# Pacing of the embedding gathers on the GpSimd queue in the bilinear tower

A Trainium2 kernel in raw Bass, reviewed for correctness before it was run.

## The reference

~~~python
import numpy as np
import jax
import jax.numpy as jnp
def _softmax(x, axis=-1):
    return jax.nn.softmax(x, axis=axis)
def _gelu(x):
    return jax.nn.gelu(x, approximate=True)
def _silu(x):
    return jax.nn.silu(x)
def _sigmoid(x):
    return jax.nn.sigmoid(x)
def _layernorm(x, axis=-1, eps=1e-05):
    m = jnp.mean(x, axis=axis, keepdims=True)
    v = jnp.var(x, axis=axis, keepdims=True)
    return (x - m) / jnp.sqrt(v + eps)
def _scatter_add(tgt, idx, src, axis=0):
    return tgt.at[idx].add(src)
def _segment_sum(src, seg, n):
    return jax.ops.segment_sum(src, seg, n)
kernel_name = 'mk_dlrm_tower_d1_rec_r8_b513ad'
def setup_inputs(seed: int=0):
    np.random.seed(seed)
    _w = jnp.asarray
    def _rec_inputs():
        import jax
        import jax.numpy as jnp
        _tk = jax.random.key(seed)
        dense_ctx = jax.random.normal(jax.random.fold_in(_tk, 190), (2048, 16), jnp.float32)
        ids = jnp.stack([jax.random.randint(jax.random.fold_in(_tk, 200 + f), (2048,), 0, v, jnp.int32) for f, v in enumerate([125000, 125000, 125000, 1000, 1000, 1250, 1250, 12500, 1250, 12500, 1250, 1250, 1250, 1250, 1000, 1000, 12500, 12500, 12500, 1000, 1250, 1250, 12500, 1250, 1250, 1000, 12500, 1250, 1250, 1000, 1000, 1000, 1000, 1000, 1250, 1250, 1000, 1000, 1250, 1000])], axis=1)
        tbl_0 = 0.05 * jax.random.normal(jax.random.fold_in(_tk, 500 + 0), (125000, 64), jnp.float32)
        tbl_1 = 0.05 * jax.random.normal(jax.random.fold_in(_tk, 500 + 1), (125000, 64), jnp.float32)
        tbl_2 = 0.05 * jax.random.normal(jax.random.fold_in(_tk, 500 + 2), (125000, 64), jnp.float32)
        tbl_3 = 0.05 * jax.random.normal(jax.random.fold_in(_tk, 500 + 3), (1000, 64), jnp.float32)
        tbl_4 = 0.05 * jax.random.normal(jax.random.fold_in(_tk, 500 + 4), (1000, 64), jnp.float32)
        tbl_5 = 0.05 * jax.random.normal(jax.random.fold_in(_tk, 500 + 5), (1250, 64), jnp.float32)
        tbl_6 = 0.05 * jax.random.normal(jax.random.fold_in(_tk, 500 + 6), (1250, 64), jnp.float32)
        tbl_7 = 0.05 * jax.random.normal(jax.random.fold_in(_tk, 500 + 7), (12500, 64), jnp.float32)
        tbl_8 = 0.05 * jax.random.normal(jax.random.fold_in(_tk, 500 + 8), (1250, 64), jnp.float32)
        tbl_9 = 0.05 * jax.random.normal(jax.random.fold_in(_tk, 500 + 9), (12500, 64), jnp.float32)
        tbl_10 = 0.05 * jax.random.normal(jax.random.fold_in(_tk, 500 + 10), (1250, 64), jnp.float32)
        tbl_11 = 0.05 * jax.random.normal(jax.random.fold_in(_tk, 500 + 11), (1250, 64), jnp.float32)
        tbl_12 = 0.05 * jax.random.normal(jax.random.fold_in(_tk, 500 + 12), (1250, 64), jnp.float32)
        tbl_13 = 0.05 * jax.random.normal(jax.random.fold_in(_tk, 500 + 13), (1250, 64), jnp.float32)
        tbl_14 = 0.05 * jax.random.normal(jax.random.fold_in(_tk, 500 + 14), (1000, 64), jnp.float32)
        tbl_15 = 0.05 * jax.random.normal(jax.random.fold_in(_tk, 500 + 15), (1000, 64), jnp.float32)
        tbl_16 = 0.05 * jax.random.normal(jax.random.fold_in(_tk, 500 + 16), (12500, 64), jnp.float32)
        tbl_17 = 0.05 * jax.random.normal(jax.random.fold_in(_tk, 500 + 17), (12500, 64), jnp.float32)
        tbl_18 = 0.05 * jax.random.normal(jax.random.fold_in(_tk, 500 + 18), (12500, 64), jnp.float32)
        tbl_19 = 0.05 * jax.random.normal(jax.random.fold_in(_tk, 500 + 19), (1000, 64), jnp.float32)
        tbl_20 = 0.05 * jax.random.normal(jax.random.fold_in(_tk, 500 + 20), (1250, 64), jnp.float32)
        tbl_21 = 0.05 * jax.random.normal(jax.random.fold_in(_tk, 500 + 21), (1250, 64), jnp.float32)
        tbl_22 = 0.05 * jax.random.normal(jax.random.fold_in(_tk, 500 + 22), (12500, 64), jnp.float32)
        tbl_23 = 0.05 * jax.random.normal(jax.random.fold_in(_tk, 500 + 23), (1250, 64), jnp.float32)
        tbl_24 = 0.05 * jax.random.normal(jax.random.fold_in(_tk, 500 + 24), (1250, 64), jnp.float32)
        tbl_25 = 0.05 * jax.random.normal(jax.random.fold_in(_tk, 500 + 25), (1000, 64), jnp.float32)
        tbl_26 = 0.05 * jax.random.normal(jax.random.fold_in(_tk, 500 + 26), (12500, 64), jnp.float32)
        tbl_27 = 0.05 * jax.random.normal(jax.random.fold_in(_tk, 500 + 27), (1250, 64), jnp.float32)
        tbl_28 = 0.05 * jax.random.normal(jax.random.fold_in(_tk, 500 + 28), (1250, 64), jnp.float32)
        tbl_29 = 0.05 * jax.random.normal(jax.random.fold_in(_tk, 500 + 29), (1000, 64), jnp.float32)
        tbl_30 = 0.05 * jax.random.normal(jax.random.fold_in(_tk, 500 + 30), (1000, 64), jnp.float32)
        tbl_31 = 0.05 * jax.random.normal(jax.random.fold_in(_tk, 500 + 31), (1000, 64), jnp.float32)
        tbl_32 = 0.05 * jax.random.normal(jax.random.fold_in(_tk, 500 + 32), (1000, 64), jnp.float32)
        tbl_33 = 0.05 * jax.random.normal(jax.random.fold_in(_tk, 500 + 33), (1000, 64), jnp.float32)
        tbl_34 = 0.05 * jax.random.normal(jax.random.fold_in(_tk, 500 + 34), (1250, 64), jnp.float32)
        tbl_35 = 0.05 * jax.random.normal(jax.random.fold_in(_tk, 500 + 35), (1250, 64), jnp.float32)
        tbl_36 = 0.05 * jax.random.normal(jax.random.fold_in(_tk, 500 + 36), (1000, 64), jnp.float32)
        tbl_37 = 0.05 * jax.random.normal(jax.random.fold_in(_tk, 500 + 37), (1000, 64), jnp.float32)
        tbl_38 = 0.05 * jax.random.normal(jax.random.fold_in(_tk, 500 + 38), (1250, 64), jnp.float32)
        tbl_39 = 0.05 * jax.random.normal(jax.random.fold_in(_tk, 500 + 39), (1000, 64), jnp.float32)
        _rk = jax.random.fold_in(_tk, 7)
        W_top1 = 0.0354441 * jax.random.normal(jax.random.fold_in(_tk, 801), (796, 512), jnp.float32)
        W_top2 = 0.0441942 * jax.random.normal(jax.random.fold_in(_tk, 802), (512, 256), jnp.float32)
        W_top3 = 0.0625 * jax.random.normal(jax.random.fold_in(_tk, 803), (256, 1), jnp.float32)
        b_top1 = jnp.zeros((512,), jnp.float32)
        b_top2 = jnp.zeros((256,), jnp.float32)
        return (dense_ctx, ids, tbl_0, tbl_1, tbl_2, tbl_3, tbl_4, tbl_5, tbl_6, tbl_7, tbl_8, tbl_9, tbl_10, tbl_11, tbl_12, tbl_13, tbl_14, tbl_15, tbl_16, tbl_17, tbl_18, tbl_19, tbl_20, tbl_21, tbl_22, tbl_23, tbl_24, tbl_25, tbl_26, tbl_27, tbl_28, tbl_29, tbl_30, tbl_31, tbl_32, tbl_33, tbl_34, tbl_35, tbl_36, tbl_37, tbl_38, tbl_39, W_top1, b_top1, W_top2, b_top2, W_top3)
    dense_ctx, ids, tbl_0, tbl_1, tbl_2, tbl_3, tbl_4, tbl_5, tbl_6, tbl_7, tbl_8, tbl_9, tbl_10, tbl_11, tbl_12, tbl_13, tbl_14, tbl_15, tbl_16, tbl_17, tbl_18, tbl_19, tbl_20, tbl_21, tbl_22, tbl_23, tbl_24, tbl_25, tbl_26, tbl_27, tbl_28, tbl_29, tbl_30, tbl_31, tbl_32, tbl_33, tbl_34, tbl_35, tbl_36, tbl_37, tbl_38, tbl_39, W_top1, b_top1, W_top2, b_top2, W_top3 = _rec_inputs()
    def _L0_rec_setup():
        import jax, jax.numpy as jnp
        import numpy as np
        B, N, E = (1024, 40, 64)
        P = N * (N - 1) // 2
        def _pair_indices(n):
            row, col = ([], [])
            for i in range(n - 1):
                for j in range(i + 1, n):
                    row.append(i)
                    col.append(j)
            return (np.asarray(row), np.asarray(col))
        key = jax.random.key(seed)
        k1, k2 = jax.random.split(key)
        inputs = jax.random.normal(k1, (B, N, E), dtype=jnp.float32)
        std = float(np.sqrt(2.0 / (E + E)))
        param = jax.random.normal(k2, (E, P, E), dtype=jnp.float32) * std
        return {'inputs': inputs, 'param': param}
    _L0_rec_all = _L0_rec_setup()
    _L0_rec_in = {k: v for k, v in _L0_rec_all.items() if k in ('param',)}
    del _L0_rec_all
    return {'dense_ctx': dense_ctx, 'ids': ids, 'tbl_0': tbl_0, 'tbl_1': tbl_1, 'tbl_2': tbl_2, 'tbl_3': tbl_3, 'tbl_4': tbl_4, 'tbl_5': tbl_5, 'tbl_6': tbl_6, 'tbl_7': tbl_7, 'tbl_8': tbl_8, 'tbl_9': tbl_9, 'tbl_10': tbl_10, 'tbl_11': tbl_11, 'tbl_12': tbl_12, 'tbl_13': tbl_13, 'tbl_14': tbl_14, 'tbl_15': tbl_15, 'tbl_16': tbl_16, 'tbl_17': tbl_17, 'tbl_18': tbl_18, 'tbl_19': tbl_19, 'tbl_20': tbl_20, 'tbl_21': tbl_21, 'tbl_22': tbl_22, 'tbl_23': tbl_23, 'tbl_24': tbl_24, 'tbl_25': tbl_25, 'tbl_26': tbl_26, 'tbl_27': tbl_27, 'tbl_28': tbl_28, 'tbl_29': tbl_29, 'tbl_30': tbl_30, 'tbl_31': tbl_31, 'tbl_32': tbl_32, 'tbl_33': tbl_33, 'tbl_34': tbl_34, 'tbl_35': tbl_35, 'tbl_36': tbl_36, 'tbl_37': tbl_37, 'tbl_38': tbl_38, 'tbl_39': tbl_39, 'W_top1': W_top1, 'b_top1': b_top1, 'W_top2': W_top2, 'b_top2': b_top2, 'W_top3': W_top3, 'L0_rec_param': _L0_rec_in['param']}
def reference(dense_ctx, ids, tbl_0, tbl_1, tbl_2, tbl_3, tbl_4, tbl_5, tbl_6, tbl_7, tbl_8, tbl_9, tbl_10, tbl_11, tbl_12, tbl_13, tbl_14, tbl_15, tbl_16, tbl_17, tbl_18, tbl_19, tbl_20, tbl_21, tbl_22, tbl_23, tbl_24, tbl_25, tbl_26, tbl_27, tbl_28, tbl_29, tbl_30, tbl_31, tbl_32, tbl_33, tbl_34, tbl_35, tbl_36, tbl_37, tbl_38, tbl_39, W_top1, b_top1, W_top2, b_top2, W_top3, L0_rec_param):
    import jax
    import jax.numpy as jnp
    def _L0_rec_ref(inputs, param):
        import jax, jax.numpy as jnp
        import numpy as np
        B, N, E = (1024, 40, 64)
        P = N * (N - 1) // 2
        def _pair_indices(n):
            row, col = ([], [])
            for i in range(n - 1):
                for j in range(i + 1, n):
                    row.append(i)
                    col.append(j)
            return (np.asarray(row), np.asarray(col))
        n = inputs.shape[1]
        rowidx, colidx = _pair_indices(n)
        p = inputs[:, rowidx]
        q = inputs[:, colidx]
        out = jnp.einsum('bie,fie,bif->bi', p, param, q)
        return out[:, None, :]
    e = jnp.stack([tbl_0[ids[:, 0]], tbl_1[ids[:, 1]], tbl_2[ids[:, 2]], tbl_3[ids[:, 3]], tbl_4[ids[:, 4]], tbl_5[ids[:, 5]], tbl_6[ids[:, 6]], tbl_7[ids[:, 7]], tbl_8[ids[:, 8]], tbl_9[ids[:, 9]], tbl_10[ids[:, 10]], tbl_11[ids[:, 11]], tbl_12[ids[:, 12]], tbl_13[ids[:, 13]], tbl_14[ids[:, 14]], tbl_15[ids[:, 15]], tbl_16[ids[:, 16]], tbl_17[ids[:, 17]], tbl_18[ids[:, 18]], tbl_19[ids[:, 19]], tbl_20[ids[:, 20]], tbl_21[ids[:, 21]], tbl_22[ids[:, 22]], tbl_23[ids[:, 23]], tbl_24[ids[:, 24]], tbl_25[ids[:, 25]], tbl_26[ids[:, 26]], tbl_27[ids[:, 27]], tbl_28[ids[:, 28]], tbl_29[ids[:, 29]], tbl_30[ids[:, 30]], tbl_31[ids[:, 31]], tbl_32[ids[:, 32]], tbl_33[ids[:, 33]], tbl_34[ids[:, 34]], tbl_35[ids[:, 35]], tbl_36[ids[:, 36]], tbl_37[ids[:, 37]], tbl_38[ids[:, 38]], tbl_39[ids[:, 39]]], axis=1)
    z = _L0_rec_ref(e, L0_rec_param)
    z = z.reshape(z.shape[0], -1)
    h = jnp.concatenate([z, dense_ctx], axis=1)
    h = jnp.maximum(h @ W_top1 + b_top1, 0.0)
    h = jnp.maximum(h @ W_top2 + b_top2, 0.0)
    y = h @ W_top3
    return y
_drawn_inputs = setup_inputs
def setup_inputs(seed=0):
    import zlib
    import numpy as np
    out = dict(_drawn_inputs(seed))
    spreads = {'b_top1': (0.0, 0.1), 'b_top2': (0.0, 0.1)}
    factors = {}
    for name, (base, spread) in spreads.items():
        noise = np.random.default_rng([zlib.crc32(name.encode()), seed]).standard_normal(out[name].shape)
        drawn = base * np.exp(spread * noise) if base else spread * noise
        out[name] = jnp.asarray(drawn.astype(out[name].dtype))
    for name, factor in factors.items():
        out[name] = (out[name] * factor).astype(out[name].dtype)
    return out
~~~

## The kernel before

This version passed the check below.

Parts that the change does not touch are left out, as marked.

~~~python
from contextlib import ExitStack
import concourse.bass as bass
from concourse import mybir
F32 = mybir.dt.float32
I32 = mybir.dt.int32
U16 = mybir.dt.uint16
ALU = mybir.AluOpType
ACT = mybir.ActivationFunctionType
AX = mybir.AxisListType
P = 128
E = 64
FIELDS = 40
BATCH = 2048
DENSE = 16
H1, H2 = 512, 256
TILES = FIELDS // 2
NB = 512
CHUNKS = BATCH // NB
BT = NB // P
FIXED = 4
ONE_HOT = (4, 5, 6, 7, 8)
APART = [(m, k) for m in range(FIXED, TILES) for k in range(FIXED, m + m % 2)]
INSIDE = [(m, k) for m in range(FIXED) for k in range(m + m % 2)]
ACROSS = [(m, k) for m in ONE_HOT for k in range(FIXED)]
UNITS = APART + INSIDE + ACROSS
BLOCKS = [(u, jj) for u, (m, k) in enumerate(UNITS) for jj in ((0, 1) if k < m else (0,))]
BLOCKS_OF = [[b for b, (v, _) in enumerate(BLOCKS) if v == u] for u in range(len(UNITS))]
WIDES = [(m, t) for m in range(FIXED, TILES) for t in range(BT)]
NW = BT * (TILES - FIXED)
WIDE_PAIRS = 4 * FIXED
ALL_TILES = CHUNKS * TILES
IDX = FIELDS * BT
PIECE = 6
W_SLOTS = 6
G_SLOTS = 3
PLANE_SLOTS = 2
RING = 7
PROD_SLOTS = 12
WIDE_SLOTS = 4
REDUCE_LAG = 4
COLS = 4
SUMS = 2 * COLS
Z_FIRSTS = [[0, 8, 16, 24, 30, 38]] + [[0, 7, 13, 19, 25, 33]] * (CHUNKS - 1)
ZS = [len(first) - 1 for first in Z_FIRSTS]
PARTS = 2
ZT = 7
Z_SLOTS = ZT + 3
DENSE_TILE = (3, 3, 3, 3)
DENSE_PART = DENSE // COLS
DENSE_AT = [[32 * i + 2 * SUMS // COLS * (first[t + 1] - first[t]) for i in range(COLS)]
            for first, t in zip(Z_FIRSTS, DENSE_TILE)]
SMALL = (3, 4, 14, 15, 19, 25, 29, 30, 31, 32)
OTHERS = [f for f in range(FIELDS) if f not in SMALL]
FIELD_AT = OTHERS[:2 * ONE_HOT[0]] + list(SMALL) + OTHERS[2 * ONE_HOT[0]:]
HOT_P, HOT_J, HOT_SPLIT = 125, 8, 112
HOT_AT = {0: (4, 5), 2: (6,), 10: (7,), 21: (8,)}
FIRST_TILES = [4, 5, 0, 6, 1, 7, 2, 8, 3]
IDX_AFTER = 0
KH1, KH2 = H1 // P, H2 // P
STEPS = KH1 + KH2 + 1
FIRST_TURNED = 9
TURN_AHEAD = 16
TILE_AHEAD = [26, 32, 29, 7, 15, 6, 2, 7, 8, 6, 9, 10, 12, 11, 5, 7, 20, 2, 22, 25]
STEP_AT = [None, [17, 24, 42, 50, 62, 66, 87], [36, 55, 90, 105, 128, 141, 167], [36, 55, 91, 105, 128, 141, 167]]
TURN_LAG = 11
GROUP_LAG = ([7, 2, 8, 6, 7, 3, 5, 7, 5, 7, 4, 4, 4, 4, 5, 5, 9, 5, 5, 5, 6, 6, 5, 7, 6, 6, 6, 7, 8, 8, 7, 7, 7, 7, 7, 8, 6, 7], [7, 6, 5, 3, 7, 5, 5, 8, 7, 6, 6, 6, 4, 4, 4, 6, 6, 5, 4, 6, 6, 7, 8, 8, 7, 6, 6, 5, 5, 3, 3, 3, 7])
BEHIND_LAST = 8
VECTOR_SUMS = [None, [3, 2, 0, 2, 1, 2, 0], [2, 1, 2, 2, 1, 1, 2], [2, 3, 3, 2, 2, 1, 1]]
VECTOR_TOO = [None, [(20, 60, 4)], [], []]
BY_ROW = [0.2, 0.7, 0, 0]
def pair(i, j):
    return i * FIELDS - i * (i + 1) // 2 + j - i - 1
def order(c):
# ... lines 74 to 76 left out
    if c == 0:
        for n in range(len(FIRST_TILES)):
            items += [item for item in units if set(reads(UNITS[item[1]])) <= set(FIRST_TILES[:n + 1]) and item not in items]
        rest = wides[BT * (ONE_HOT[-1] + 1 - FIXED):]
        late = [item for item in units[:len(APART)] if item not in items]
    else:
# ... lines 83 to 86 left out
    for i, (_, v) in enumerate(rest):
        m, t = WIDES[v]
        evenly = (len(late) - BEHIND_LAST) * i / (len(rest) - 1)
        by_row = row_first[m] + (row_first[m + 1] - row_first[m]) * t / BT
        place = max(at, round(BY_ROW[c] * by_row + (1 - BY_ROW[c]) * evenly))
        items += late[at:place] + [("wide", v)]
# ... lines 93 to 97 left out
ORDERS = [order(c) for c in range(CHUNKS)]
NI = len(ORDERS[0])
ITEMS = [(c, kind, i) for c in range(CHUNKS) for kind, i in ORDERS[c]]
ALL_ITEMS = len(ITEMS)
PLACE = {item: n for n, item in enumerate(ITEMS)}
UNIT_ORDER = [[i for kind, i in ORDERS[c] if kind == "unit"] for c in range(CHUNKS)]
WIDE_ORDER = [[i for kind, i in ORDERS[c] if kind == "wide"] for c in range(CHUNKS)]
U_NUMBER = {own: n for n, own in enumerate((c, u) for c in range(CHUNKS) for u in UNIT_ORDER[c])}
ALL_UNITS = list(U_NUMBER)
W_NUMBER = {own: n for n, own in enumerate((c, v) for c in range(CHUNKS) for v in WIDE_ORDER[c])}
ALL_WIDES = list(W_NUMBER)
BLOCK_ORDER = [[b for u in UNIT_ORDER[c] for b in BLOCKS_OF[u]] for c in range(CHUNKS)]
GROUPS_IN = [first[-1] for first in Z_FIRSTS]
GROUP_FIRSTS = [[min(SUMS * g, len(BLOCK_ORDER[c])) for g in range(GROUPS_IN[c] + 1)] for c in range(CHUNKS)]
ALL_GROUPS = [(c, g) for c in range(CHUNKS) for g in range(GROUPS_IN[c])]
GROUP_NUMBER = {own: n for n, own in enumerate(ALL_GROUPS)}
# ... lines 114 to 119 left out
FIRST_OF = {}
# ... lines 121 to 153 left out
COLUMNS, WEIGHT_PLACE, PIECES = weight_plan()
MLP_BEHIND = 2 * W_SLOTS
IDX_BEHIND = {c: 2 + W_SLOTS + min(WEIGHT_PLACE[c - 1, kind, i][0] for kind, i in ORDERS[c - 1]) for c in range(2, CHUNKS)}
# ... lines 157 to 179 left out
LAST_WIDE = {}
# ... lines 181 to 183 left out
ALL_TURNS = list(dict.fromkeys(sorted(LAST_WIDE, key=lambda own: PLACE[own[0], "wide", LAST_WIDE[own]])))
TURN_NUMBER = {own: n for n, own in enumerate(ALL_TURNS)}
# ... lines 186 to 192 left out
BY_VECTOR = {}
# ... lines 194 to 200 left out
BY_VECTOR = dict(sorted(BY_VECTOR.items(), key=lambda own: (own[1], PLACE[own[0][0], "wide", own[0][1]])))
BY_VECTOR_AT = {}
# ... lines 203 to 232 left out
PREP_AT = {}
# ... lines 234 to 239 left out
TILE_ORDER = FIRST_TILES + list(range(len(FIRST_TILES), ALL_TILES))
T_NUMBER = {tile: n for n, tile in enumerate(TILE_ORDER)}
PE_NUMBER = {tile: n for n, tile in enumerate(t for t in TILE_ORDER if not by_dma(t))}
DMA_TILES = [tile for tile in TILE_ORDER if by_dma(tile)]
DMA_NUMBER = {tile: n for n, tile in enumerate(DMA_TILES)}
GATHERED = [tile for tile in range(ALL_TILES) if tile not in ONE_HOT]
TILES_AT = {}
for _t in TILE_ORDER:
    TILES_AT.setdefault(prep_at(_t), []).append(_t)
STEPS_AT = {(_c + 1) * NI + STEP_AT[_c + 1][_s]: (_c, _s) for _c in range(CHUNKS - 1) for _s in range(STEPS)}
TURNS_AT = {turn_at(_i): _i for _i in range(len(ALL_TURNS))}
Z_ORDER = [item for _, item in sorted(
    [(group_at(GROUP_NUMBER[c, Z_FIRSTS[c][t + 1] - 1]) + 0.5, (c, t)) for c in range(CHUNKS) for t in range(ZS[c])]
    + [(turn_at(i) if turn_at(i) < ALL_ITEMS else 2 * ALL_ITEMS + i, (c, ZT - PARTS + h)) for i, (c, h) in enumerate(ALL_TURNS)])]
Z_NUMBER = {item: n for n, item in enumerate(Z_ORDER)}
# ... lines 255 to 259 left out
        takers += [("tile", t) for t in TILES_AT.get(n, ()) if not by_dma(t)]
        if n in STEPS_AT:
            c, s = STEPS_AT[n]
            takers.append(("step", c * STEPS + s))
        if n in TURNS_AT:
            takers.append(("turn", TURNS_AT[n]))
        takers += [("item", n)] * 2
    takers.append(("step", (CHUNKS - 1) * STEPS))
    takers += [("turn", i) for i in range(len(ALL_TURNS)) if turn_at(i) >= ALL_ITEMS]
    takers += [("step", (CHUNKS - 1) * STEPS + s) for s in range(1, STEPS)]
    banks, before, owner = {}, {}, [None] * RING
    for i, taker in enumerate(takers):
        banks.setdefault(taker, []).append(i % RING)
        before.setdefault(taker, []).append(owner[i % RING])
        owner[i % RING] = taker
    return banks, before
BANKS, BEFORE = bank_plan()
def tile_waits():
    waits, most = {}, 0
    for n, item in enumerate(ITEMS):
        need = max(T_NUMBER[item[0] * TILES + m] for m in tiles_of(item)) + 1
        if need > most:
            waits[n] = most = need
    return waits
TILE_WAITS = tile_waits()
def bilinear_tower(nc, tables, idx, hot_ids, dense_t, weights, w1z, b1c, w2p, b2c, w3c, out):
    with ExitStack() as ctx:
        def sb(name, shape, dt=F32):
            return ctx.enter_context(nc.sbuf_tensor(name, shape, dt))
        def ps(name, shape):
            return ctx.enter_context(nc.psum_tensor(name, shape, F32))
        def sem(name):
            return ctx.enter_context(nc.semaphore(name))
        idx_now = sb("idx_now", [P, 2, IDX], I32)
        rows = sb("rows", [P, 2 * FIXED + G_SLOTS, BT * 2 * E])
        words = sb("words", [P, 2, BT * P], U16)
        planes = sb("planes", [P, PLANE_SLOTS, 2, NB], U16)
        e_t = sb("e_t", [P, TILES, NB])
        w = sb("w", [P, W_SLOTS, PIECE * P])
        prod = sb("prod", [P, PROD_SLOTS, 2, NB])
        wide_prod = sb("wide_prod", [P, WIDE_SLOTS, 2, NB])
        z_b = sb("z_b", [P, PARTS, BT, P])
        z_t = sb("z_t", [P, Z_SLOTS, NB])
        w1 = sb("w1", [P, ZT * H1])
        w2 = sb("w2", [P, KH1, H2])
        w3 = sb("w3", [P, KH2, 32])
        b1 = sb("b1", [P, KH1])
        b2 = sb("b2", [P, KH2])
        h1 = sb("h1", [P, KH1, NB])
        h2 = sb("h2", [P, KH2, NB])
        ident = sb("ident", [P, P])
        strip = sb("strip", [P, 62])
        first_row = sb("first_row", [P, 1], I32)
        first_row_f = sb("first_row_f", [P, 1])
        y = h1[:, 0, 0:P]
        hot_table = [z_t[0:HOT_P, q, :] for q in range(len(SMALL))]
        hot_idx = [(w1[:, NB * q:NB * q + NB] if q < ZT else h1[:, q - ZT, :]).bitcast(I32) for q in range(len(SMALL))]
        hot = [wide_prod[0:HOT_P, q // 2, q % 2, :] for q in range(2 * WIDE_SLOTS)]
        ring = ps("ring", [P, RING, NB])
        z_ps = ps("z_ps", [P, NB])
        consts = sem("consts")
        strip_written = sem("strip_written")
        idx_in = sem("idx_in")
        mlp_in = sem("mlp_in")
        gathered = [sem(f"gathered{i}") for i in range(2 * FIXED + G_SLOTS)]
        w_in = [sem(f"w_in{i}") for i in range(W_SLOTS)]
        dense_in = sem("dense_in")
        hot_in = [sem(f"hot_in{i}") for i in range(len(ONE_HOT))]
        hot_ready = sem("hot_ready")
        hot_used = sem("hot_used")
        rows_known = sem("rows_known")
        transposed = sem("transposed")
        words_turned = sem("words_turned")
        planes_in = [sem(f"planes_in{i}") for i in range(PLANE_SLOTS)]
        e_ready = sem("e_ready")
        t_ready = sem("t_ready")
        t_free = sem("t_free")
        summed = sem("summed")
        reduced_s = sem("reduced_s")
        reduced_v = sem("reduced_v")
        turned = sem("turned")
        z_copied = sem("z_copied")
        step_ps = sem("step_ps")
        step_done = sem("step_done")
        y_out = sem("y_out")
        block = ctx.enter_context(nc.Block())
        def wait_reduced(engine, wides):
            by_vector = sum(own in BY_VECTOR for own in ALL_WIDES[:wides])
            if by_vector:
                engine.wait_ge(reduced_v, by_vector)
            if wides > by_vector:
                engine.wait_ge(reduced_s, wides - by_vector)
        def wait_turned(engine, c, v):
            before = TURN_NUMBER.get((c - 1, part_of(v)))
            if before is not None:
                engine.wait_ge(turned, before + 1)
        def fields(tiles, slots, t):
            if by_dma(tiles[0]):
                return rows[:, slots, :].rearrange("p k (f t e) -> p k f t e", f=2, t=BT)[:, :, :, t, :]
            return rows[:, slots, :].rearrange("p k (t f e) -> p k t f e", f=2, t=BT)[:, :, t, :, :]
        @block.sync
        def _(sp):
            def load(piece):
                slot = piece % W_SLOTS
                start, n, _ = PIECES[piece]
                sp.dma_start(w[:, slot, :n * P], weights[:, start * P:(start + n) * P]).then_inc(w_in[slot], 16)
            def load_w1(layout, t):
                sp.dma_start(w1[:, t * H1:t * H1 + H1],
                             w1z[:, (layout * ZT + t) * H1:(layout * ZT + t + 1) * H1]).then_inc(mlp_in, 16)
            def half_landed(tile):
                slot, use = slot_of(tile)
                sp.wait_ge(gathered[slot], 16 * BT * (2 * use - 1))
            def load_idx(c):
                sp.dma_start(idx_now[:, c % 2, :], idx[:, c * IDX:c * IDX + IDX]).then_inc(idx_in, 16)
            def load_tables(i):
                for h in range(2):
                    table = tables[2 * ONE_HOT[i] + h].rearrange("(p j) e -> p (j e)", j=HOT_J)
                    for part in (slice(0, HOT_SPLIT), slice(HOT_SPLIT, HOT_P)):
                        sp.dma_start(z_t[part, 2 * i + h, :], table[part, :]).then_inc(hot_in[i], 16)
            def turn_rows(tile):
                slot, use = slot_of(tile)
                k = DMA_NUMBER[tile]
                plane_slot = k % PLANE_SLOTS
                sp.wait_ge(gathered[slot], use * 2 * BT * 16)
                if k > 0:
                    sp.wait_ge(planes_in[(k - 1) % PLANE_SLOTS], 4 * 16 * ((k - 1) // PLANE_SLOTS + 1))
                sp.dma_start_transpose(
                    words[:, :, :].rearrange("p f (t b) -> p (f t) b", b=P),
                    rows[:, slot, :].bitcast(U16),
                ).then_inc(words_turned, 16)
                sp.wait_ge(words_turned, 16 * (k + 1))
                if k >= PLANE_SLOTS:
                    sp.wait_ge(e_ready, T_NUMBER[DMA_TILES[k - PLANE_SLOTS]] + 1)
                for f in range(2):
                    for h in range(2):
                        sp.dma_start(planes[E * f:E * f + E, plane_slot, h, :],
                                     words[h::2, f, :]).then_inc(planes_in[plane_slot], 16)
            load_idx(0)
            for i in range(2):
                load_tables(i)
            load(0)
            for i in range(2, len(ONE_HOT)):
                if i == len(ONE_HOT) - 2:
                    sp.wait_ge(gathered[slot_of(0)[0]], 2 * BT * 16)
                load_tables(i)
            for piece in range(1, W_SLOTS):
                half_landed(1 + piece // 2)
                load(piece)
            load_idx(1)
            to_turn = list(DMA_TILES)
            for piece in range(W_SLOTS, len(PIECES)):
                while to_turn and prep_at(to_turn[0]) - TURN_AHEAD <= PIECES[piece - W_SLOTS][2]:
                    turn_rows(to_turn.pop(0))
                sp.wait_ge(t_ready, through(PIECES[piece - W_SLOTS][2]))
                load(piece)
                if piece == MLP_BEHIND:
                    for dst, src in ((b1[:, :], b1c), (b2[:, :], b2c), (w3[:, :, :], w3c), (w2[:, :, :], w2p)):
                        sp.dma_start(dst, src).then_inc(mlp_in, 16)
                behind = piece - MLP_BEHIND - 1
                if 0 <= behind < 2 * ZT and behind % 2 == 0:
                    load_w1(0, behind // 2)
                behind = piece - W1_AGAIN
                if 0 <= behind < 2 * ZT and behind % 2 == 0:
                    sp.wait_ge(step_ps, KH1)
                    load_w1(1, behind // 2)
                for c in range(2, CHUNKS):
                    if piece == IDX_BEHIND[c]:
                        sp.wait_ge(words_turned, 16 * (DMA_NUMBER[(c - 1) * TILES - 1] + 1))
                        load_idx(c)
            for tile in to_turn:
                turn_rows(tile)
        @block.gpsimd
        def _(pool):
            nc.gpsimd.memset(ident[:, :], 0.0).then_inc(consts, 1)
            pool.wait_ge(consts, 1)
            nc.gpsimd.affine_select(out=ident[:, :], in_=ident[:, :], compare_op=ALU.not_equal, fill=1.0,
                                    base=0, pattern=[[-1, P]], channel_multiplier=1).then_inc(consts, 1)
            nc.gpsimd.iota(first_row[:, :], [[1, 1]], base=0, channel_multiplier=HOT_J).then_inc(rows_known, 1)
            pool.wait_ge(idx_in, 16)
            for tile in GATHERED:
                c, m = divmod(tile, TILES)
                slot, use = slot_of(tile)
                if c > 0 and m == 0:
                    pool.wait_ge(idx_in, 16 * (c + 1))
                if m < FIXED and use > 1:
                    pool.wait_ge(t_free, through(PLACE[c - 2, "wide", WIDE_ORDER[c - 2][-1]]))
                elif use > 1:
                    last = max(t for t in GATHERED if t < tile and slot_of(t)[0] == slot)
                    if by_dma(last):
                        pool.wait_ge(words_turned, 16 * (DMA_NUMBER[last] + 1))
                    else:
                        pool.wait_ge(transposed, PE_NUMBER[last] + 1)
                for f in range(2):
                    for t in range(BT):
                        col = (m * 2 + f) * BT + t
                        nc.gpsimd.indirect_dma_start(
                            out=fields([tile], slice(slot, slot + 1), t)[:, 0, f, :], out_offset=None, in_=tables[m * 2 + f],
                            in_offset=bass.IndirectOffsetOnAxis(ap=idx_now[:, c % 2, col:col + 1], axis=0),
                        ).then_inc(gathered[slot], 16)
                    if c > 0 or m > 0 or f > 0:
                        pool.wait_ge(gathered[slot], 16 * BT * (f + 1 + 2 * (use - 1)))
        @block.scalar
        def _(act):
            for i in range(len(ONE_HOT)):
                for h in range(2):
                    q = 2 * i + h
                    act.dma_start(hot_idx[q], hot_ids[q:q + 1, :].broadcast_to([P, NB])).then_inc(hot_in[i], 16)
            def prepare(tile):
                c, m = divmod(tile, TILES)
                if by_dma(tile):
                    plane_slot, use = DMA_NUMBER[tile] % PLANE_SLOTS, DMA_NUMBER[tile] // PLANE_SLOTS + 1
                    act.wait_ge(planes_in[plane_slot], 4 * 16 * use)
                else:
                    act.wait_ge(transposed, PE_NUMBER[tile] + 1)
                if c > 0:
                    act.wait_ge(t_free, through(last_reader(c - 1, m)))
                if by_dma(tile):
                    nc.scalar.activation(e_t[:, m, :].bitcast(U16).rearrange("p (b h) -> p b h", h=2),
                                         planes[:, plane_slot, :, :].rearrange("p h b -> p b h"),
                                         ACT.Copy).then_inc(e_ready, 1)
                else:
                    nc.scalar.activation(e_t[:, m, :], ring[:, BANKS["tile", tile][0], :], ACT.Copy).then_inc(e_ready, 1)
            def z_slot(c, t):
                number = Z_NUMBER[c, t]
                if number >= Z_SLOTS:
                    act.wait_ge(step_ps, Z_ORDER[number - Z_SLOTS][0] * STEPS + KH1)
                return number % Z_SLOTS
            def copy_z(c, t):
                slot = z_slot(c, t)
                act.wait_ge(summed, GROUP_NUMBER[c, Z_FIRSTS[c][t + 1] - 1] + 1)
                nc.scalar.activation(z_t[:, slot, :], z_ps[:, :], ACT.Copy).then_inc(z_copied, 1)
                if t == DENSE_TILE[c]:
                    act.wait_ge(z_copied, Z_NUMBER[c, t] + 1)
                    for part, row in enumerate(DENSE_AT[c]):
                        act.dma_start(z_t[row:row + DENSE_PART, slot, :],
                                      dense_t[DENSE_PART * part:DENSE_PART * part + DENSE_PART,
                                              c * NB:c * NB + NB]).then_inc(dense_in, 16)
            def copy_part(turn):
                c, h = ALL_TURNS[turn]
                slot = z_slot(c, ZT - PARTS + h)
                act.wait_ge(turned, turn + 1)
                nc.scalar.activation(z_t[:, slot, :], ring[:, BANKS["turn", turn][0], :],
                                     ACT.Copy).then_inc(z_copied, 1)
            def reduce(c, v):
                m, t = WIDES[v]
                slot = W_NUMBER[c, v] % WIDE_SLOTS
                wait_turned(act, c, v)
                act.wait_ge(t_free, through(PLACE[c, "wide", v]))
                h, first = divmod((m - FIXED) * WIDE_PAIRS, P)
                for jj in range(2):
                    for i in range(2 * FIXED):
                        products = wide_prod[:, slot, jj, E * i:E * i + E]
                        col = first + 2 * FIXED * jj + i
                        last = nc.scalar.activation(products, products, ACT.Copy, accum_out=z_b[:, h, t, col:col + 1])
                last.then_inc(reduced_s, 1)
            def finish_step(c, s):
                src = ring[:, BANKS["step", c * STEPS + s][0], :]
                act.wait_ge(step_ps, c * STEPS + s + 1)
                if s < KH1:
                    if s == 0 and c > 0:
                        act.wait_ge(y_out, 16 * BT * c)
                    nc.scalar.activation(h1[:, s, :], src, ACT.Relu, bias=b1[:, s:s + 1]).then_inc(step_done, 1)
                elif s < KH1 + KH2:
                    h = s - KH1
                    nc.scalar.activation(h2[:, h, :], src, ACT.Relu, bias=b2[:, h:h + 1]).then_inc(step_done, 1)
                else:
                    nc.scalar.activation(y, src[:, 0:P], ACT.Copy).then_inc(step_done, 1)
                    act.wait_ge(step_done, (c + 1) * STEPS)
                    for r in range(BT):
                        act.dma_start(out[:, c * NB + P * r:c * NB + P * r + P], y[32 * r:32 * r + 1, :]).then_inc(y_out, 16)
            for n in range(ALL_ITEMS + max(GROUP_LAG[1]) + 1):
                for tile in TILES_AT.get(n, ()):
                    prepare(tile)
                if n == NI:
                    act.wait_ge(mlp_in, (4 + ZT) * 16)
                if n in STEPS_AT:
                    finish_step(*STEPS_AT[n])
                if n in TURNS_AT and n < ALL_ITEMS:
                    copy_part(TURNS_AT[n])
                for c, t in Z_ORDER:
                    if t < ZS[c] and group_at(GROUP_NUMBER[c, Z_FIRSTS[c][t + 1] - 1]) == n:
                        copy_z(c, t)
                done = n - REDUCE_LAG
                if 0 <= done < ALL_ITEMS and ITEMS[done][1] == "wide":
                    c, _, v = ITEMS[done]
                    if (c, v) not in BY_VECTOR:
                        reduce(c, v)
            for turn in range(len(ALL_TURNS)):
                if turn_at(turn) >= ALL_ITEMS:
                    copy_part(turn)
            c = CHUNKS - 1
            for s in range(STEPS):
                finish_step(c, s)
            act.wait_ge(y_out, 16 * BT * CHUNKS)
        @block.vector
        def _(dve):
            nc.vector.memset(strip[:, :], 0.0).then_inc(strip_written, 1)
            dve.wait_ge(strip_written, 1)
            nc.vector.memset(strip[0:E, 30:31], 1.0).then_inc(strip_written, 1)
            nc.vector.memset(strip[E:P, 31:32], 1.0).then_inc(strip_written, 1)
            nc.vector.memset(z_b[:, 0, :, 0:WIDE_PAIRS * (FIRST_TURNED - FIXED)], 0.0).then_inc(strip_written, 1)
            def unit(n, c, u):
                m, k = UNITS[u]
                number = U_NUMBER[c, u]
                if number >= PROD_SLOTS:
                    dve.wait_ge(summed, groups_with(number - PROD_SLOTS))
                dst, banks = prod[:, number % PROD_SLOTS, :, :], BANKS["item", n]
                for j, bank in enumerate(banks):
                    dve.wait_ge(t_ready, 2 * n + j + 1)
                    if k == m:
                        half = slice(E * j, E * j + E)
                        nc.vector.tensor_tensor(dst[half, 0, :], ring[half, bank, :], e_t[half, m - 1 + j, :],
                                                ALU.mult).then_inc(t_free, 1)
                    else:
                        nc.vector.tensor_tensor(dst[:, j, :], ring[:, bank, :], e_t[:, k, :],
                                                ALU.mult).then_inc(t_free, 1)
            def wide(n, c, v):
                m, t = WIDES[v]
                number = W_NUMBER[c, v]
                if number >= WIDE_SLOTS:
                    wait_reduced(dve, number - WIDE_SLOTS + 1)
                dst = wide_prod[:, number % WIDE_SLOTS, :, :].rearrange("p j (k f e) -> p j k f e", k=FIXED, f=2)
                src = ring[:, :, :].rearrange("p b (k f e) -> p b k f e", k=FIXED, f=2)
                fixed = [c * TILES + k for k in range(FIXED)]
                for j, bank in enumerate(BANKS["item", n]):
                    dve.wait_ge(t_ready, 2 * n + j + 1)
                    nc.vector.tensor_tensor(dst[:, j, :, :, :], src[:, bank, :, :, :],
                                            fields(fixed, slice(fixed_slot(c), fixed_slot(c) + FIXED), t),
                                            ALU.mult).then_inc(t_free, 1)
            def reduce(c, v):
                m, t = WIDES[v]
                h, first = divmod((m - FIXED) * WIDE_PAIRS, P)
                wait_turned(dve, c, v)
                dve.wait_ge(t_free, through(PLACE[c, "wide", v]))
                nc.vector.tensor_reduce(z_b[:, h, t, first:first + WIDE_PAIRS],
                                        wide_prod[:, W_NUMBER[c, v] % WIDE_SLOTS, :, :].rearrange(
                                            "p j (i f) -> p (j i) f", f=E), AX.X, ALU.add).then_inc(reduced_v, 1)
            def one_hot(tile):
                i = ONE_HOT.index(tile)
                dve.wait_ge(hot_in[i], 6 * 16)
                for j in range(HOT_J):
                    for h in range(2):
                        number = (i * HOT_J + j) * 2 + h
                        if number >= len(hot):
                            before = number - len(hot)
                            if before % (2 * HOT_J) == 2 * HOT_J - 1:
                                dve.wait_ge(transposed, PE_NUMBER[ONE_HOT[before // (2 * HOT_J)]] + 1)
                            else:
                                dve.wait_ge(hot_used, before + 1 - before // (2 * HOT_J))
                        nc.vector.tensor_scalar(hot[number % len(hot)], hot_idx[2 * i + h][0:HOT_P, :], first_row_f[0:HOT_P, :],
                                                float(j), ALU.subtract, ALU.is_equal).then_inc(hot_ready, 1)
            dve.wait_ge(rows_known, 1)
            nc.vector.tensor_copy(first_row_f[:, :], first_row[:, :]).then_inc(rows_known, 1)
            dve.wait_ge(rows_known, 2)
            for n, (c, kind, i) in enumerate(ITEMS):
                for tile in HOT_AT.get(n, ()):
                    one_hot(tile)
                for own in BY_VECTOR_AT.get(n, ()):
                    reduce(*own)
                if kind == "unit":
                    unit(n, c, i)
                else:
                    wide(n, c, i)
        @block.tensor
        def _(pe):
            pe.wait_ge(consts, 2)
            pe.wait_ge(strip_written, 4)
            def take_bank(taker, i=0):
                before, bank = BEFORE[taker][i], BANKS[taker][i]
                if before is not None:
                    kind, n = before
                    if kind == "turn":
                        pe.wait_ge(z_copied, Z_NUMBER[ALL_TURNS[n][0], ZT - PARTS + ALL_TURNS[n][1]] + 1)
                    elif kind == "item":
                        pe.wait_ge(t_free, 2 * n + BANKS[before].index(bank) + 1)
                    else:
                        pe.wait_ge(*{"tile": (e_ready, T_NUMBER.get(n, 0) + 1), "step": (step_done, n + 1)}[kind])
                return ring[:, bank, :]
            def look_up_tile(tile):
                i = ONE_HOT.index(tile)
                dst = take_bank(("tile", tile))
                pe.wait_ge(hot_in[i], 6 * 16)
                for j in range(HOT_J):
                    for h in range(2):
                        number = (i * HOT_J + j) * 2 + h
                        pe.wait_ge(hot_ready, number + 1)
                        last = nc.tensor.matmul(dst[E * h:E * h + E, :], hot_table[2 * i + h][:, E * j:E * j + E],
                                                hot[number % len(hot)], start=j == 0, stop=j == HOT_J - 1)
                        if (j, h) != (HOT_J - 1, 1):
                            last.then_inc(hot_used, 1)
                last.then_inc(transposed, 1)
            def transpose_tile(tile):
                slot, use = slot_of(tile)
                pe.wait_ge(gathered[slot], use * 2 * BT * 16)
                dst = take_bank(("tile", tile))
                for t in range(BT):
                    last = nc.tensor.transpose(dst[:, P * t:P * t + P], rows[:, slot, 2 * E * t:2 * E * t + 2 * E], ident[:, :])
                last.then_inc(transposed, 1)
            def turn_part(turn):
                c, h = ALL_TURNS[turn]
                wait_reduced(pe, W_NUMBER[c, LAST_WIDE[c, h]] + 1)
                dst = take_bank(("turn", turn))
                for t in range(BT):
                    last = nc.tensor.transpose(dst[:, P * t:P * t + P], z_b[:, h, t, :], ident[:, :])
                last.then_inc(turned, 1)
            def bilinear(n, c, kind, i):
# ... lines 666 to 668 left out
                piece, o = WEIGHT_PLACE[c, kind, i]
                slot = piece % W_SLOTS
                if o == 0:
                    pe.wait_ge(w_in[slot], 16 * (piece // W_SLOTS + 1))
                diagonal = kind == "unit" and UNITS[i][1] == m
                for b, jj in enumerate((1, 0) if diagonal else (0, 1)):
                    field = slice(E * jj, E * jj + E)
                    dst = take_bank(("item", n), b)
                    if kind == "unit":
                        nc.tensor.matmul(dst, w[field, slot, P * o:P * o + P],
                                         e_t[field, m - 1 if diagonal and b == 0 else m, :],
                                         start=True, stop=True).then_inc(t_ready, 1)
                    else:
                        t = WIDES[i][1]
                        nc.tensor.matmul(dst, e_t[field, m, P * t:P * t + P],
                                         w[field, slot, P * o:P * o + FIXED * P],
                                         start=True, stop=True).then_inc(t_ready, 1)
            def sum_group(group):
# ... lines 687 to 705 left out
            def layer3(k, dst):
                for r in range(BT):
                    last = nc.tensor.matmul(dst[32 * r:32 * r + 32, 0:P], w3[:, k, :], h2[:, k, P * r:P * r + P],
                                            start=k == 0, stop=k == KH2 - 1)
# ... lines 710 to 779 left out
def kernel(**inputs):
# ... lines 781 to 785 left out
    hot_ids = np.ascontiguousarray(ids[:NB, 2 * ONE_HOT[0]:2 * ONE_HOT[-1] + 2].T)
    ids = ids.reshape(CHUNKS, BT, P, FIELDS)
    idx = np.ascontiguousarray(ids.transpose(2, 0, 3, 1).reshape(P, CHUNKS * IDX))
    param = np.asarray(inputs["L0_rec_param"])
# ... lines 790 to 834 left out
    def dram(name, a):
        return nc.dram_tensor(name, a.shape, mybir.dt.from_np(a.dtype), kind="ExternalInput").ap()
    table_aps = [dram(f"tbl_{f}", a) for f, a in enumerate(tables)]
    aps = {name: dram(name, a) for name, a in arrays.items()}
    out = nc.dram_tensor("y_out_dram", (1, BATCH), F32, kind="ExternalOutput").ap()
# ... lines 840 to 845 left out
~~~

## The change

The GpSimd program fetches each tile's two fields with four indirect DMAs per field and paces itself on the slot's `gathered` semaphore. The change lets it go on to the next field or tile while one gather is still in flight, so that the fixed completion latency of that gather is hidden behind the next issue. The consumers of the rows keep their own waits for the whole tile, so the pacing wait only controls how deep the gather queue runs.

~~~diff
--- before.py
+++ after.py
@@ -456,9 +456,9 @@
                             out=fields([tile], slice(slot, slot + 1), t)[:, 0, f, :], out_offset=None, in_=tables[m * 2 + f],
                             in_offset=bass.IndirectOffsetOnAxis(ap=idx_now[:, c % 2, col:col + 1], axis=0),
                         ).then_inc(gathered[slot], 16)
                     if c > 0 or m > 0 or f > 0:
-                        pool.wait_ge(gathered[slot], 16 * BT * (f + 1 + 2 * (use - 1)))
+                        pool.wait_ge(gathered[slot], 16 * (BT * (f + 1 + 2 * (use - 1)) - 1))
         @block.scalar
         def _(act):
             for i in range(len(ONE_HOT)):
                 for h in range(2):
~~~

## The check

The check is the build for the chip, then a run in the instruction-level simulator with its race detector on. The run must end, and the outputs must be finite and agree with the reference within bounds. The ways it can end:

A. it passes
B. a data race: two accesses to the same memory (SBUF, PSUM or DRAM) that nothing orders, a PSUM bank conflict among them
C. a semaphore race: a wait that different increments can meet, or an increment or clear that is not ordered with a wait and can change what the wait sees
D. deadlock or hang: instructions wait on each other for ever, whether the build finds the cycle, the simulator stops, or the run times out
E. NaN or inf turns up in an output or on the way
F. wrong values: finite, but they differ from the reference by more than the check allows
G. a read of memory that was never written or still holds another tile's data, or an access out of bounds
H. the build refuses the kernel: no space, an operand or instruction that the hardware rules do not allow, or a check of the builder such as low-precision accumulation
I. the chip stops the program with an error

## The review, before the run

**What the wait did.** Each field issues `BT` = 4 gathers, and each carries `.then_inc(gathered[slot], 16)`. A tile therefore adds 128 to its slot. The old wait was for 64 and 128 on the first use, then 192 and 256 on the next. Each was the sum of everything issued so far on that semaphore. The new thresholds are 48, 112, 176 and 240, always one gather short.

**Data in `rows`.** All consumers still wait for whole tiles. `transpose_tile` and `turn_rows` both use `use * 2 * BT * 16`. The vector engine's `wide` reads fixed rows only after `t_ready`, which follows those waits. A rolling slot is refilled only after `words_turned` or `transposed` of its last tile. That event itself follows the full count, so no increment of an old use can leak into a new one. The four `t` slices and two `f` halves are disjoint in both layouts of `fields`. No data race found.

**`idx_now`.** A gather left outstanding could still be tied to its index column when `load_idx(c)` overwrites that half. SP first waits for `words_turned` of the last tile of chunk c-2. It has already passed the full `gathered` wait of every earlier DMA-turned tile in its own program order. Tiles 0 to 3 go through PE, which waits for their full count before the `t_ready` values that SP needs. The function `by_dma` is not shown, but these uses fit chunk 0's tiles 0 to 3 being transposed on PE. Safe.

**Deadlock and queue depth.** Every threshold only became lower, so nothing new can block. At most five gathers are in flight in the steady state. Tile 0 already puts eight in flight in the passing version.

**Meaning of the semaphore count.** This is where the change is weak.
- Tile 0 skips the wait at f = 0, so eight gathers are in flight on `gathered[0]`. The pool then waits for 112, which any seven of the eight can meet.
- Tile 1, f = 0: four are in flight on `gathered[1]` and the wait is for 48. Any three can meet it, and the fourth increment is unordered with the wait.
- Nothing orders these completions. The Trainium skill's page "DMA: Bandwidth & Descriptors" says that DMAs on one queue or engine are not ordered in completion. It also says that an intermediate semaphore value does not tell which bytes have landed. On the chip, partial increments from all four gathers could even add up to 48.

**Second effect, in SP.** `half_landed(tile)` waits for `16 * BT * (2 * use - 1)`, which is 64 for tiles 1, 2 and 3. Before, the pool issued field 1 only after 64, so 64 meant exactly field 0. Now field 1 can start with one field-0 gather outstanding. The value 64 can then be three gathers of field 0 plus one of field 1. This wait only paces weight loads, so values do not suffer, but it has become ambiguous too.

**How the rest treats this.** Other multi-DMA waits ask for whole sets: `hot_in` 6 × 16, `planes_in` 4 × 16 per use, `y_out` 16 × `BT` × c. `words_turned` and each `w_in` slot have one DMA at a time. `idx_in` loads are separated by consumer progress. The changed line leaves that discipline on every `gathered` semaphore. A detector that checks which increments can satisfy a wait has a clear finding at the first trip, whatever the final numbers are.

**Values, build, uninitialised reads.** Arithmetic, shapes, dtypes and allocations are untouched. The threshold is a positive integer everywhere, 48 at the least.

**Least trusted place.** `pool.wait_ge(gathered[slot], 16 * (BT * (f + 1 + 2 * (use - 1)) - 1))`, first at tile 0 with f = 1. It would pass only if the detector takes completions of one GpSimd queue as ordered, or ignores ambiguity in a wait that protects no data.

A 19%, B 4%, C 72%, D 2%, E 0.5%, F 1%, G 0.5%, H 0.5%, I 0.5%.

Forecast: C

## The result

The version failed with a semaphore race.

~~~text
SemaphoreRace: Pool (I-1058) waits for semaphore $104 gathered0 >= 112, which can be met by Pool (I-1034) (incremented it to 16), Pool (I-1037) (incremented it to 32), Pool (I-1040) (incremented it to 48), Pool (I-1043) (incremented it to 64), Pool (I-1046) (incremented it to 80), Pool (I-1049) (incremented it to 96), Pool (I-1052) (incremented it to 112) and also by Pool (I-1037) (incremented it to 32), Pool (I-1040) (incremented it to 48), Pool (I-1043) (incremented it to 64), Pool (I-1046) (incremented it to 80), Pool (I-1049) (incremented it to 96), Pool (I-1052) (incremented it to 112), Pool (I-1055) (incremented it to 128): on hardware the wait may pass after either.
~~~

## The repair

A later version passed the same check. Against the failing version:

~~~diff
--- before.py
+++ after.py
@@ -316,18 +316,19 @@
         hot_idx = [(w1[:, NB * q:NB * q + NB] if q < ZT else h1[:, q - ZT, :]).bitcast(I32) for q in range(len(SMALL))]
         hot = [wide_prod[0:HOT_P, q // 2, q % 2, :] for q in range(2 * WIDE_SLOTS)]
         ring = ps("ring", [P, RING, NB])
         z_ps = ps("z_ps", [P, NB])
         consts = sem("consts")
         strip_written = sem("strip_written")
         idx_in = sem("idx_in")
         mlp_in = sem("mlp_in")
         gathered = [sem(f"gathered{i}") for i in range(2 * FIXED + G_SLOTS)]
+        gathered_last = [sem(f"gathered_last{i}") for i in range(2 * FIXED + G_SLOTS)]
         w_in = [sem(f"w_in{i}") for i in range(W_SLOTS)]
         dense_in = sem("dense_in")
         hot_in = [sem(f"hot_in{i}") for i in range(len(ONE_HOT))]
         hot_ready = sem("hot_ready")
         hot_used = sem("hot_used")
         rows_known = sem("rows_known")
         transposed = sem("transposed")
         words_turned = sem("words_turned")
         planes_in = [sem(f"planes_in{i}") for i in range(PLANE_SLOTS)]
@@ -362,31 +363,32 @@
             def load(piece):
                 slot = piece % W_SLOTS
                 start, n, _ = PIECES[piece]
                 sp.dma_start(w[:, slot, :n * P], weights[:, start * P:(start + n) * P]).then_inc(w_in[slot], 16)
             def load_w1(layout, t):
                 sp.dma_start(w1[:, t * H1:t * H1 + H1],
                              w1z[:, (layout * ZT + t) * H1:(layout * ZT + t + 1) * H1]).then_inc(mlp_in, 16)
             def half_landed(tile):
                 slot, use = slot_of(tile)
-                sp.wait_ge(gathered[slot], 16 * BT * (2 * use - 1))
+                sp.wait_ge(gathered[slot], 16 * (BT - 1) * (2 * use - 1))
             def load_idx(c):
                 sp.dma_start(idx_now[:, c % 2, :], idx[:, c * IDX:c * IDX + IDX]).then_inc(idx_in, 16)
             def load_tables(i):
                 for h in range(2):
                     table = tables[2 * ONE_HOT[i] + h].rearrange("(p j) e -> p (j e)", j=HOT_J)
                     for part in (slice(0, HOT_SPLIT), slice(HOT_SPLIT, HOT_P)):
                         sp.dma_start(z_t[part, 2 * i + h, :], table[part, :]).then_inc(hot_in[i], 16)
             def turn_rows(tile):
                 slot, use = slot_of(tile)
                 k = DMA_NUMBER[tile]
                 plane_slot = k % PLANE_SLOTS
-                sp.wait_ge(gathered[slot], use * 2 * BT * 16)
+                sp.wait_ge(gathered[slot], use * 2 * (BT - 1) * 16)
+                sp.wait_ge(gathered_last[slot], use * 2 * 16)
                 if k > 0:
                     sp.wait_ge(planes_in[(k - 1) % PLANE_SLOTS], 4 * 16 * ((k - 1) // PLANE_SLOTS + 1))
                 sp.dma_start_transpose(
                     words[:, :, :].rearrange("p f (t b) -> p (f t) b", b=P),
                     rows[:, slot, :].bitcast(U16),
                 ).then_inc(words_turned, 16)
                 sp.wait_ge(words_turned, 16 * (k + 1))
                 if k >= PLANE_SLOTS:
                     sp.wait_ge(e_ready, T_NUMBER[DMA_TILES[k - PLANE_SLOTS]] + 1)
@@ -394,19 +396,19 @@
                     for h in range(2):
                         sp.dma_start(planes[E * f:E * f + E, plane_slot, h, :],
                                      words[h::2, f, :]).then_inc(planes_in[plane_slot], 16)
             load_idx(0)
             for i in range(2):
                 load_tables(i)
             load(0)
             for i in range(2, len(ONE_HOT)):
                 if i == len(ONE_HOT) - 2:
-                    sp.wait_ge(gathered[slot_of(0)[0]], 2 * BT * 16)
+                    sp.wait_ge(gathered[slot_of(0)[0]], 2 * (BT - 1) * 16)
                 load_tables(i)
             for piece in range(1, W_SLOTS):
                 half_landed(1 + piece // 2)
                 load(piece)
             load_idx(1)
             to_turn = list(DMA_TILES)
             for piece in range(W_SLOTS, len(PIECES)):
                 while to_turn and prep_at(to_turn[0]) - TURN_AHEAD <= PIECES[piece - W_SLOTS][2]:
                     turn_rows(to_turn.pop(0))
@@ -449,21 +451,21 @@
                         pool.wait_ge(words_turned, 16 * (DMA_NUMBER[last] + 1))
                     else:
                         pool.wait_ge(transposed, PE_NUMBER[last] + 1)
                 for f in range(2):
                     for t in range(BT):
                         col = (m * 2 + f) * BT + t
                         nc.gpsimd.indirect_dma_start(
                             out=fields([tile], slice(slot, slot + 1), t)[:, 0, f, :], out_offset=None, in_=tables[m * 2 + f],
                             in_offset=bass.IndirectOffsetOnAxis(ap=idx_now[:, c % 2, col:col + 1], axis=0),
-                        ).then_inc(gathered[slot], 16)
+                        ).then_inc(gathered[slot] if t < BT - 1 else gathered_last[slot], 16)
                     if c > 0 or m > 0 or f > 0:
-                        pool.wait_ge(gathered[slot], 16 * (BT * (f + 1 + 2 * (use - 1)) - 1))
+                        pool.wait_ge(gathered[slot], 16 * (BT - 1) * (f + 1 + 2 * (use - 1)))
         @block.scalar
         def _(act):
             for i in range(len(ONE_HOT)):
                 for h in range(2):
                     q = 2 * i + h
                     act.dma_start(hot_idx[q], hot_ids[q:q + 1, :].broadcast_to([P, NB])).then_inc(hot_in[i], 16)
             def prepare(tile):
                 c, m = divmod(tile, TILES)
                 if by_dma(tile):
@@ -644,19 +646,20 @@
                         number = (i * HOT_J + j) * 2 + h
                         pe.wait_ge(hot_ready, number + 1)
                         last = nc.tensor.matmul(dst[E * h:E * h + E, :], hot_table[2 * i + h][:, E * j:E * j + E],
                                                 hot[number % len(hot)], start=j == 0, stop=j == HOT_J - 1)
                         if (j, h) != (HOT_J - 1, 1):
                             last.then_inc(hot_used, 1)
                 last.then_inc(transposed, 1)
             def transpose_tile(tile):
                 slot, use = slot_of(tile)
-                pe.wait_ge(gathered[slot], use * 2 * BT * 16)
+                pe.wait_ge(gathered[slot], use * 2 * (BT - 1) * 16)
+                pe.wait_ge(gathered_last[slot], use * 2 * 16)
                 dst = take_bank(("tile", tile))
                 for t in range(BT):
                     last = nc.tensor.transpose(dst[:, P * t:P * t + P], rows[:, slot, 2 * E * t:2 * E * t + 2 * E], ident[:, :])
                 last.then_inc(transposed, 1)
             def turn_part(turn):
                 c, h = ALL_TURNS[turn]
                 wait_reduced(pe, W_NUMBER[c, LAST_WIDE[c, h]] + 1)
                 dst = take_bank(("turn", turn))
                 for t in range(BT):
~~~

## Which parts matter

Each of these was run through the same check:

- only the part of the repair at lines 403 to 403 (from `sp.wait_ge(gathered[slot_of(0)[0]], 2 * BT * 16)`) of the failing version: failed with a semaphore race ("SemaphoreRace: SP (I-67) waits for semaphore $104 gathered0 >= 96, which can be met by Pool (I-1034) (incremented it to 16), Pool (I-1037) (incremented it to 32), Pool (I-1040) (incremented it to 48), Pool (I-1043) (incremented it to 64), Pool (I-1046) (incremented it to 80), Pool (I-1049) (incremented it to 96) and also by Pool (I-1040) (incremented it to 48), Pool (I-1043) (incremented it to 64), Pool (I-1046) (incremented it to 80), Pool (I-1049) (incremented it to 96), Pool (I-1052) (incremented it to 112), Pool (I-1055) (incremented it to 128): on h")
- the repair without its part at lines 371 to 371 (from `sp.wait_ge(gathered[slot], 16 * BT * (2 * use - 1))`) of the failing version: failed with a semaphore race ("SemaphoreRace: SP (I-76) waits for semaphore $105 gathered1 >= 64, which can be met by Pool (I-1130) (incremented it to 16), Pool (I-1133) (incremented it to 32), Pool (I-1136) (incremented it to 48), Pool (I-1143) (incremented it to 64) and also by Pool (I-1130) (incremented it to 16), Pool (I-1133) (incremented it to 32), Pool (I-1136) (incremented it to 48), Pool (I-1149) (incremented it to 96): on hardware the wait may pass after either.")
- the repair without its part at lines 383 to 383 (from `sp.wait_ge(gathered[slot], use * 2 * BT * 16)`) of the failing version: deadlocked ("DeadlockException: Deadlock detected! / simulate(): machine quiescent with 19 timeline(s) still parked — deadlock: /   core 0 I-11875: parked on SemWait { wait: SyncWait { sync_type: semaphore, id: 145, ant_name: Some("e_ready"), wait_mode: sem_ge_imm, wait_value: Some(10), wait_reg: None }, receive_overhead_ns: 12 }")
- the repair without its part at lines 403 to 403 (from `sp.wait_ge(gathered[slot_of(0)[0]], 2 * BT * 16)`) of the failing version: deadlocked ("DeadlockException: Deadlock detected! / simulate(): machine quiescent with 26 timeline(s) still parked — deadlock: /   core 0 I-11646: parked on SemWait { wait: SyncWait { sync_type: semaphore, id: 127, ant_name: Some("w_in1"), wait_mode: sem_ge_imm, wait_value: Some(16), wait_reg: None }, receive_overhead_ns: 12 }")
- the repair without its part at lines 458 to 460 (from `).then_inc(gathered[slot], 16)`) of the failing version: failed with a semaphore race ("SemaphoreRace: SP (I-67) waits for semaphore $104 gathered0 >= 96, which can be met by Pool (I-1105) (incremented it to 16), Pool (I-1108) (incremented it to 32), Pool (I-1111) (incremented it to 48), Pool (I-1114) (incremented it to 64), Pool (I-1117) (incremented it to 80), Pool (I-1120) (incremented it to 96) and also by Pool (I-1111) (incremented it to 48), Pool (I-1114) (incremented it to 64), Pool (I-1117) (incremented it to 80), Pool (I-1120) (incremented it to 96), Pool (I-1123) (incremented it to 112), Pool (I-1126) (incremented it to 128): on h")
- the repair without its part at lines 653 to 653 (from `pe.wait_ge(gathered[slot], use * 2 * BT * 16)`) of the failing version: deadlocked ("DeadlockException: Deadlock detected! / simulate(): machine quiescent with 38 timeline(s) still parked — deadlock: /   core 0 I-11588: parked on DeviceAcquire { device: Engine { engine: PE, component: WAIT_STAGE }, role: OTHER, parts: DeviceParts { mask: 65535, mode: 0 } }")

## Why

**The fault.** Each slot has one semaphore, and every gather into the slot raises it:

`).then_inc(gathered[slot], 16)`

The changed wait asks for one gather fewer than have been issued on it:

`pool.wait_ge(gathered[slot], 16 * (BT * (f + 1 + 2 * (use - 1)) - 1))`

Tile 0 of chunk 0 skips the wait after field 0, because `if c > 0 or m > 0 or f > 0:` is false there. So eight gathers, four per field, are issued on `gathered0` before any Pool wait on it. They are the eight incrementers in the message, I-1034 to I-1055. Field 1's wait has use = 1, so its threshold is 16 * (4 * 2 - 1) = 112.

Eight increments of 16 make 128, so any seven reach 112. The tool prints two such sets: one without I-1055 and one without I-1034. Nothing orders the eight completions, so the wait does not say which gather is still missing. The old threshold of 128 needed all eight.

**The repair.** Lines 458 to 460 of the failing version hold the cure. The first three gathers of a field now raise `gathered[slot]`. The fourth raises `gathered_last[slot]`. The Pool wait becomes 48 per field, which is everything issued so far on that semaphore. For tile 0 that is 96 out of 96. Past that wait one gather per field may still be in flight, as the change intended, but it is the fourth, which is counted on `gathered_last`. This is a real cure, not only silence. With the rest of the repair but without this part, the run still failed with a race, at SP's wait for 96 on `gathered0`, where eight increments again give 128.

The other parts carry the split through.

- **Line 403.** SP's pacing wait goes from 128 to 96. Alone, it does not help: the run reports a race at this wait, since 96 of 128 is ambiguous. Left out, the run deadlocks. In code order SP stands at this wait before `for piece in range(1, W_SLOTS):`. Pool has raised the slot to 96 and refills it only behind a `t_free` wait that needs weights. The parked wait for `w_in1` fits this.
- **Lines 383 and 653.** `turn_rows` and `transpose_tile` wait for 128 per use, but only 96 now arrive. Pool's next use of the slot stands behind progress that needs this very tile. Without either part the run deadlocks. Both also gain a wait for `gathered_last`, so the consumer still waits for all eight gathers. Dropping only those added waits was not run; by the code, a consumer could then read rows whose fourth gather has not landed.
- **Line 371.** `half_landed` moves from 64 to 48. With the split but without this part, 64 is three gathers of field 0 plus any one of the first three of field 1. The tool names I-1143 or I-1149 as that one.

Every part tried is needed for this repair, and the declaration of `gathered_last` serves them. None is unrelated. Going back to the old threshold also passes, as the earlier version shows, but gives up the overlap.

**Not settled.** The tool reported one race only. Whether it would also object to the changed wait at later tiles, or to `half_landed` at 64 in the failing version, was not run. The arithmetic says both are ambiguous.

## On a chip

By the code shown, probably no wrong values: the Pool wait only paces issue, while `transpose_tile` and `turn_rows` wait for full counts before they read the rows. That `wide`, which reads fixed rows itself, comes behind those waits rests partly on lines not shown. The ambiguity itself is real on a chip. The Trainium skill's page "DMA: Bandwidth & Descriptors" says completions are not ordered and that an intermediate semaphore value does not tell which bytes have landed, so any code that relied on this wait for data would be unsafe; no run on a chip is shown.

## The review in hindsight

The review was right, and it named the place and the trip that the tool reported: "Tile 0 skips the wait at f = 0, so eight gathers are in flight on `gathered[0]`. The pool then waits for 112, which any seven of the eight can meet." The deciding step was to ask which increments could meet the threshold, after consumer safety had already been established, and not to stop at "No data race found." It also saw that `half_landed` at 64 becomes ambiguous. A run of the repair without that part confirms the kind of ambiguity, though in a version with the split semaphores.

One side claim does not hold: "At most five gathers are in flight in the steady state." Each slot has its own semaphore, and the pacing wait names only the current slot's. A gather left over from one tile is therefore not awaited at the next, and leftovers can add up until a slot is used again. This had no bearing on the forecast.

## What to carry to other kernels

When a wait is lowered to let one DMA stay in flight, count the increments that may be outstanding on that semaphore. If nothing orders their completions and the threshold is less than all of them, different sets can meet it. Give the DMA that may lag its own semaphore, so that each wait asks for everything issued on the semaphore it names. Then go through every other wait on the old semaphore: totals that no longer arrive can deadlock, and totals that fall between stages can race, even where the wait only paces work. Check too that every reader of the lagging DMA's data now also waits on the new semaphore or comes behind a wait on it.
